# A change to a kernel

A Trainium2 kernel in Tile for eight cores. Each change is traced through the code before it is run; then its result is given, and at the end why.

## The inputs

From the reference program:

~~~python
kernel_name = 'mk_conv_attn_hybrid_d2_conv_nchw256_r4_436eb7'
~~~

The reference program's inputs, by name, type and shape, before any split over the cores:

~~~text
x: bfloat16 [16, 64, 16, 16]
L0_conv_W1: bfloat16 [64, 64]
L0_conv_b1: bfloat16 [64]
L0_conv_Wl: bfloat16 [9, 256, 128]
L0_conv_bl: bfloat16 [9, 128]
L0_conv_Wr: bfloat16 [9, 256, 128]
L0_conv_Wf: bfloat16 [128, 256]
L0_conv_bf: bfloat16 [256]
L0_conv_W2: bfloat16 [64, 64]
L0_conv_b2: bfloat16 [64]
L1_attn_W_in: bfloat16 [64, 256]
L1_attn_b_in: bfloat16 [256]
L1_attn_W_conv: bfloat16 [128, 128]
L1_attn_b_conv: bfloat16 [128]
L1_attn_A_log: bfloat16 [128, 16]
L1_attn_W_bc: bfloat16 [128, 32]
L1_attn_b_bc: bfloat16 [32]
L1_attn_W_dt: bfloat16 [128, 128]
L1_attn_b_dt: bfloat16 [128]
L1_attn_W_out: bfloat16 [128, 64]
L1_attn_b_out: bfloat16 [64]
L1_ffn_Wr: bfloat16 [64, 8]
L1_ffn_br: bfloat16 [8]
L1_ffn_ln_g: bfloat16 [8, 64]
L1_ffn_ln_b: bfloat16 [8, 64]
L1_ffn_W1: bfloat16 [8, 64, 256]
L1_ffn_b1: bfloat16 [8, 256]
L1_ffn_W2: bfloat16 [8, 256, 64]
L1_ffn_b2: bfloat16 [8, 64]
~~~

## The kernel

This version passes the check below.

~~~python
import contextlib
import ml_dtypes
import numpy as np
import concourse.bass as bass
import concourse.tile as tile
from concourse import mybir
F = mybir.ActivationFunctionType
A = mybir.AluOpType
BF = mybir.dt.bfloat16
F32 = mybir.dt.float32
EDGES = [("A", "B"), ("B", "A"), ("A", "C"), ("C", "A"), ("B", "C"), ("C", "B"), ("A", "A"), ("B", "B"), ("C", "C")]
NODES = {"A": (0, 32), "B": (32, 48), "C": (48, 64)}
TYPES = "ABC"
def input_shard_spec():
    return {"x": (("core_a", "core_b", "hbm"), None, None, None)}
def const_tables():
    eye = np.eye(128, dtype=np.float32)
    M = np.zeros((128, 134), np.float32)
    mask = np.zeros((128, 134), np.float32)
    ind9 = np.zeros((128, 128), np.float32)
    for b in range(2):
        M[np.arange(64), 64 * b + np.arange(64)] = 1
        mask[64 * b : 64 * b + 64, 64 * b : 64 * b + 64] = 1
        for ti, t in enumerate(TYPES):
            lo, hi = NODES[t]
            M[lo:hi, 128 + 2 * ti + b] = 1.0 / (hi - lo)
            mask[64 * b : 64 * b + 64, 128 + 2 * ti + b] = 1
            for i, e in enumerate(EDGES):
                if e[1] == t:
                    ind9[i, 64 * b + lo : 64 * b + hi] = 1
    pair = np.kron(np.eye(64), np.full((2, 2), 0.5)).astype(np.float32)
    bd = np.kron(np.eye(2), np.full((64, 64), 1.0 / 64)).astype(np.float32)
    bd0 = np.zeros((128, 128), np.float32)
    bd0[0:64] = 1.0 / 64
    cent = eye - bd
    Ez = np.zeros((128, 248), np.float32)
    Ez[np.arange(128), 120 + np.arange(128) // 16] = 1
    diag8 = np.tile(np.eye(8, dtype=np.float32).reshape(1, 64), (128, 1))
    S = np.zeros((128, 16, 8, 16), np.float32)
    for k in range(128):
        S[k, k // 8, k % 8, :] = 1
    b16 = lambda v: np.ascontiguousarray(v.reshape(128, -1).astype(ml_dtypes.bfloat16))
    raw = lambda v: np.ascontiguousarray(v).view(ml_dtypes.bfloat16)
    t1 = dict(pair=raw(pair), ident=b16(eye), M=b16(M), mask=b16(mask))
    t4 = dict(cent=b16(cent))
    t5 = dict(ind9=b16(ind9))
    t2 = dict(bd=b16(bd), bd0=b16(bd0), Ez=b16(Ez), diag8=b16(diag8))
    t3 = dict(S=b16(S))
    out = []
    for t in (t1, t2, t3, t4, t5):
        pos, cols = {}, 0
        for k, v in t.items():
            pos[k] = (cols, cols + v.shape[1])
            cols += v.shape[1]
        out.append((np.concatenate(list(t.values()), axis=1), pos))
    return out
def kernel(tc, ins, outs):
    nc = tc.nc
    out = outs[0]
    (c1v, c1p), (c2v, c2p), (c3v, c3p), (c4v, _), (c5v, _) = const_tables()
    with (
        tc.sbuf_pool(name="w", bufs=1) as wp,
        tc.sbuf_pool(name="s", bufs=2) as sp,
        tc.sbuf_pool(name="c", bufs=3) as cp,
        tc.sbuf_pool(name="a", bufs=12) as ap_,
        tc.psum_pool(name="big", bufs=3) as pbig,
        tc.psum_pool(name="mm", bufs=2) as pmm,
        tc.psum_pool(name="y", bufs=3) as py,
    ):
        def mm(dt=F32):
            return pmm.tile([128, 512], dt, name="mm")
        def big():
            return pbig.tile([128, 2, 256], F32, name="big")
        def W(shape, name, dt=BF):
            return wp.tile(shape, dt, name=name)
        ordered = contextlib.ExitStack()
        ordered.enter_context(tc.manual_schedule())
        q = nc.sync
        g = nc.gpsimd
        dup = lambda ap, n: ap.unsqueeze(0).broadcast_to([2, *n])
        half = lambda t: t[:]
        x = W([128, 256], "x")
        q.dma_start(out=x[:], in_=ins["x"][:].rearrange("b c h w -> (b c) (h w)"))
        c1 = W(list(c1v.shape), "c1")
        q.dma_start(out=c1[:], in_=nc.inline_tensor(c1v, "const_table_1")[:])
        w1d = W([128, 64], "w1d")
        q.dma_start(out=w1d[:], in_=dup(ins["L0_conv_W1"][:], [64, 64]))
        nc.scalar.preload_act_table_set("natural_log_exp_and_others")
        w1T = W([128, 129], "w1T")
        nc.vector.memset(w1T[64:128, :], 0.0)
        g.dma_start(out=w1T[0:64, 128:129], in_=ins["L0_conv_b1"][:].unsqueeze(1))
        wr = W([128, 9, 2, 128], "wr")
        for t in range(3):
            q.dma_start(out=wr[:, 3 * t : 3 * t + 3], in_=ins["L0_conv_Wr"][3 * t : 3 * t + 3].rearrange("i (p j) h -> p i j h", j=2))
        wl = W([128, 9, 2, 128], "wl")
        for t in range(3):
            q.dma_start(out=wl[:, 3 * t : 3 * t + 3], in_=ins["L0_conv_Wl"][3 * t : 3 * t + 3].rearrange("i (p j) h -> p i j h", j=2))
        w2bd = W([128, 128], "w2bd")
        nc.vector.memset(w2bd[:], 0.0)
        for b in range(2):
            r = slice(64 * b, 64 * b + 64)
            q.dma_start(out=w2bd[r, r], in_=ins["L0_conv_W2"][:])
        cent = W([128, 128], "cent")
        q.dma_start(out=cent[:], in_=nc.inline_tensor(c4v, "const_table_4")[:])
        cent = cent[:]
        wz = W([128, 512], "wz")
        nc.vector.memset(wz[:], 0.0)
        wf = W([128, 256], "wf")
        q.dma_start(out=wf[:], in_=ins["L0_conv_Wf"][:])
        bl = W([9, 128], "bl")
        g.dma_start(out=bl[:], in_=ins["L0_conv_bl"][:])
        ind9 = W([9, 128], "ind9")
        g.dma_start(out=ind9[:], in_=nc.inline_tensor(c5v[0:9], "const_table_5")[:])
        bfr = W([1, 256], "bfr")
        g.dma_start(out=bfr[:], in_=ins["L0_conv_bf"][:].unsqueeze(0))
        b2col = W([128, 1], "b2col")
        g.dma_start(out=b2col[:], in_=dup(ins["L0_conv_b2"][:].unsqueeze(1), [64, 1]))
        ones = W([1, 256], "ones")
        nc.vector.memset(ones[:], 1.0)
        epsb = W([128, 1], "epsb", F32)
        nc.vector.memset(epsb[:], 1e-5)
        vec = W([32, 128], "vec")
        nc.vector.memset(vec[:], 0.0)
        wfu = W([128, 2, 128], "wfu")
        nc.gpsimd.memset(wfu[:], 0.0)
        wing = W([128, 2, 128], "wing")
        nc.vector.memset(wing[:], 0.0)
        R = W([128, 2, 72], "R")
        nc.vector.memset(R[:], 0.0)
        win = W([128, 256], "win")
        q.dma_start(out=win[:], in_=dup(ins["L1_attn_W_in"][:], [64, 256]))
        wconv = W([128, 128], "wconv")
        q.dma_start(out=wconv[:], in_=ins["L1_attn_W_conv"][:])
        c2 = W(list(c2v.shape), "c2")
        q.dma_start(out=c2[:], in_=nc.inline_tensor(c2v, "const_table_2")[:])
        wdt = W([128, 128], "wdt")
        q.dma_start(out=wdt[:], in_=ins["L1_attn_W_dt"][:])
        wbc = W([128, 32], "wbc")
        q.dma_start(out=wbc[:], in_=ins["L1_attn_W_bc"][:])
        lgb = W([16, 64], "lgb")
        q.dma_start(out=lgb[0:8, :], in_=ins["L1_ffn_ln_g"][:])
        q.dma_start(out=lgb[8:16, :], in_=ins["L1_ffn_ln_b"][:])
        w1f = W([64, 8, 256], "w1f")
        q.dma_start(out=w1f[:], in_=ins["L1_ffn_W1"][:].rearrange("e d h -> d e h"))
        b1f = W([8, 256], "b1f")
        q.dma_start(out=b1f[:], in_=ins["L1_ffn_b1"][:])
        wrt = W([64, 8], "wrt")
        q.dma_start(out=wrt[:], in_=ins["L1_ffn_Wr"][:])
        brr = W([1, 8], "brr")
        q.dma_start(out=brr[:], in_=ins["L1_ffn_br"][:].unsqueeze(0))
        wout = W([128, 64], "wout")
        q.dma_start(out=wout[:], in_=ins["L1_attn_W_out"][:])
        woT = W([64, 129], "woT")
        q.dma_start(out=woT[:, 128:129], in_=ins["L1_attn_b_out"][:].unsqueeze(1))
        bo = W([1, 72], "bo")
        q.dma_start(out=bo[:, 0:64], in_=ins["L1_attn_b_out"][:].unsqueeze(0))
        c3 = W(list(c3v.shape), "c3")
        q.dma_start(out=c3[:], in_=nc.inline_tensor(c3v, "const_table_3")[:])
        w2f = W([128, 8, 2, 64], "w2f")
        q.dma_start(out=w2f[:], in_=ins["L1_ffn_W2"][:].rearrange("e (p j) d -> p e j d", j=2))
        b2f = W([8, 64], "b2f")
        q.dma_start(out=b2f[:], in_=ins["L1_ffn_b2"][:])
        g.dma_start(out=vec[0:16, :], in_=ins["L1_attn_A_log"][:].rearrange("(g c) n -> g (c n)", c=8))
        g.dma_start(out=vec[16:18, :], in_=ins["L1_attn_b_in"][:].rearrange("(a b) -> a b", a=2))
        g.dma_start(out=vec[18:19, :], in_=ins["L1_attn_b_conv"][:].unsqueeze(0))
        g.dma_start(out=vec[19:20, :], in_=ins["L1_attn_b_dt"][:].unsqueeze(0))
        g.dma_start(
            out=vec[20:22, :].rearrange("k (c n) -> k c n", n=16),
            in_=ins["L1_attn_b_bc"][:].rearrange("(k n) -> k n", k=2).unsqueeze(1).broadcast_to([2, 8, 16]),
        )
        part1 = lambda k: c1[:, c1p[k][0] : c1p[k][1]]
        part2 = lambda k: c2[:, c2p[k][0] : c2p[k][1]]
        pair = part1("pair").bitcast(F32)
        ident, M, mask = part1("ident"), part1("M"), part1("mask")
        bd, bd0, Ez, diag8 = (part2(k) for k in ("bd", "bd0", "Ez", "diag8"))
        S = c3[:].rearrange("p (g m) -> p g m", g=16)
        junk = py.tile([128, 512], F32, name="yp")
        def warm(n, cols=512):
            for _ in range(n):
                nc.tensor.matmul(junk[:, 0:cols], wz[:, 0:128], wz[:, 0:cols], start=True, stop=True)
        warm(5)
        warm(2, 256)
        warm(1, 128)
        st = W([128, 6], "st", F32)
        nc.vector.bn_stats(st[:], x[:])
        mv = W([128, 2], "mv", F32)
        nc.vector.bn_aggr(mv[:], st[:])
        nc.vector.scalar_tensor_tensor(mv[:, 1:2], mv[:, 0:1], mv[:, 0:1], mv[:, 1:2], A.mult, A.add)
        pw1 = mm(BF)
        pg = mm()
        nc.tensor.matmul(pg[:, 0:2], pair, mv[:], start=True, stop=True)
        nc.tensor.transpose(pw1[0:64, 0:128], w1d[:], ident)
        nc.scalar.copy(w1T[0:64, 0:128], pw1[0:64, 0:128])
        pxc = big()
        pxcv = pxc[:, 0, :]
        warm(2, 256)
        pw1b = big()
        nc.tensor.matmul(pw1b[:, 0, 0:134], w1T[:, 0:128], M, start=True, stop=True)
        pb1 = big()
        nc.tensor.matmul(pb1[0:1, 0, 0:134], w1T[:, 128:129], M, start=True, stop=True)
        po = py.tile([128, 512], F32, name="yp")
        warm(3, 256)
        gm = W([128, 2], "gm", F32)
        nc.vector.tensor_copy(gm[:], pg[:, 0:2])
        gv = W([128, 1], "gv", F32)
        nc.vector.scalar_tensor_tensor(gv[:], gm[:, 0:1], gm[:, 0:1], gm[:, 1:2], A.mult, A.subtract)
        gr = W([128, 1], "gr", F32)
        nc.scalar.activation(gr[:], gv[:], F.Ln, bias=epsb[:], scale=-1.0)
        nc.scalar.activation(gr[:], gr[:], F.Exp, scale=-0.5)
        w1bd = W([128, 134], "w1bd")
        nc.vector.tensor_mul(w1bd[:], pw1b[:, 0, 0:134], mask)
        b1row = W([1, 134], "b1row")
        nc.scalar.copy(b1row[:], pb1[0:1, 0, 0:134])
        xn = W([128, 256], "xn")
        nc.vector.tensor_scalar(xn[:], x[:], gm[:, 0:1], gr[:], A.subtract, A.mult)
        xv = xn[:].rearrange("p (f j) -> p j f", j=2)
        hf = W([128, 2, 134], "hf")
        phs = []
        for j in range(2):
            ph = mm()
            nc.tensor.matmul(ph[:, 0:134], xv[:, j, :], w1bd[:], start=True, stop=False)
            nc.tensor.matmul(ph[:, 0:134], ones[:, 0:128], b1row[:], start=False, stop=True)
            (nc.vector.tensor_copy if j == 0 else nc.scalar.copy)(hf[:, j, :], ph[:, 0:134])
        ov = po[:, 0:128].rearrange("p (b n) -> p b n", b=2)
        nc.tensor.matmul(po[:, 0:128], bl[:], ind9[:], start=True, stop=False)
        pf = big()
        nc.tensor.matmul(pf[:, 0, :], ones[:, 0:128], bfr[:], start=True, stop=False)
        for i, (src, dst) in enumerate(EDGES):
            lo, hi = NODES[dst]
            for j in range(2):
                nc.tensor.matmul(
                    ov[:, :, lo:hi], wr[:, i, j, :],
                    hf[:, j, 0:128].rearrange("p (b n) -> p b n", b=2)[:, :, lo:hi],
                    start=False, stop=False,
                )
        for i, (src, dst) in enumerate(EDGES):
            lo, hi = NODES[dst]
            m = 128 + 2 * TYPES.index(src)
            for j in range(2):
                nc.tensor.matmul(
                    ov[:, :, lo:hi], wl[:, i, j, :],
                    hf[:, j, m : m + 2].unsqueeze(2).broadcast_to([128, 2, hi - lo]),
                    start=False, stop=(i == 8 and j == 1),
                )
        pw2 = mm(BF)
        nc.tensor.transpose(pw2[:, 0:128], w2bd[:], ident)
        w2T = W([128, 128], "w2T")
        nc.vector.tensor_copy(w2T[:], pw2[:, 0:128])
        orl = W([128, 128], "orl")
        nc.scalar.activation(orl[:], po[:, 0:128], F.Relu, scale=1.0 / 3)
        pT2 = mm(BF)
        nc.tensor.transpose(pT2[:, 0:128], win[:, 0:128], ident)
        winT = W([128, 128], "winT")
        nc.vector.tensor_copy(winT[:], pT2[:, 0:128])
        nc.tensor.matmul(pf[:, 0, :], orl[:], wf[:], start=False, stop=True)
        pw2c = mm()
        nc.tensor.matmul(pw2c[:, 0:128], w2T[:], cent, start=True, stop=True)
        w2c = W([128, 128], "w2c")
        nc.scalar.copy(w2c[:], pw2c[:, 0:128])
        of = W([128, 256], "of")
        nc.vector.tensor_copy(of[:], pf[:, 0, :])
        b2bc = b2col[:, 0:1].broadcast_to([128, 256])
        nc.tensor.matmul(pxcv, cent, x[:], start=True, stop=False)
        nc.tensor.matmul(pxcv, cent, b2bc, start=False, stop=False)
        nc.tensor.matmul(pxcv, w2c[:], of[:], start=False, stop=True)
        pT = mm(BF)
        nc.tensor.transpose(pT[:, 0:32], vec[:], ident[0:32, 0:32])
        vt = W([128, 32], "vt", F32)
        binb = W([128, 1], "binb")
        nc.vector.tensor_copy(binb[:], pT[:, 16:17])
        nc.vector.tensor_copy(vt[:], pT[:, 0:32])
        pwf = mm()
        nc.tensor.matmul(pwf[:, 0:128], winT[:], wconv[:], start=True, stop=True)
        nc.tensor.matmul(pwf[:, 128:129], wconv[:], binb[:], start=True, stop=True)
        for b in range(2):
            r = slice(64 * b, 64 * b + 64)
            nc.vector.tensor_copy(wfu[r, b, :], pwf[r, 0:128])
            nc.gpsimd.tensor_copy(wing[r, b, :], win[r, 128:256])
        sq = W([128, 256], "sq")
        nc.scalar.activation(sq[:], pxcv, F.Square)
        aneg = W([128, 16], "aneg", F32)
        nc.scalar.activation(aneg[:], vt[:, 0:16], F.Exp)
        xcb = W([128, 256], "xcb")
        nc.vector.tensor_copy(xcb[:], pxcv)
        bfu = W([128, 2], "bfu", F32)
        nc.vector.tensor_add(bfu[:, 0:1], pwf[:, 128:129], vt[:, 18:19])
        nc.vector.tensor_scalar(bfu[:, 1:2], bfu[:, 0:1], -1.0, None, A.mult)
        warm(1)
        pvv = big()
        nc.tensor.matmul(pvv[:, 0, :], bd0, sq[:], start=True, stop=True)
        warm(2)
        pz0 = big()
        nc.tensor.matmul(pz0[:, 0, :], wfu[:, 0, :], xcb[:], start=True, stop=True)
        lr = W([128, 2, 256], "lr", F32)
        nc.scalar.activation(lr[:, 0, :], pvv[:, 0, :], F.Ln, bias=epsb[:])
        nc.scalar.activation(lr[:, 0, :], lr[:, 0, :], F.Exp, scale=-0.5)
        nc.tensor.matmul(pvv[:, 1, :], bd, sq[:], start=True, stop=True)
        tch = W([128, 256], "tch")
        pt = py.tile([128, 512], F32, name="yp")
        nc.tensor.matmul(pt[:, 0:256], ident, x[:], start=True, stop=False)
        nc.tensor.matmul(pt[:, 0:256], ident, b2bc, start=False, stop=False)
        nc.tensor.matmul(pt[:, 0:256], w2bd[:], of[:], start=False, stop=True)
        warm(2)
        xl = W([128, 256], "xl")
        wbr = W([128, 2, 8, 16], "wbr")
        nc.gpsimd.tensor_copy(wbr[:], wbc[:].rearrange("p (k n) -> p k n", k=2).unsqueeze(2).broadcast_to([128, 2, 8, 16]))
        w1a = W([128, 8, 256], "w1a")
        nc.gpsimd.memset(w1a[64:128], 0.0)
        xas = [W([128, 256], f"xa{b}") for b in range(2)]
        for b in range(2):
            nc.gpsimd.memset(xas[b][64:128, :], 0.0)
            nc.gpsimd.memset(xas[b][64:65, :], 1.0)
        nvt = W([128, 32], "nvt", F32)
        xc = W([128, 2, 256], "xc")
        dt = W([128, 2, 256], "dt")
        u = W([128, 2, 256], "u")
        gate = W([128, 2, 256], "gate")
        bcs = [[W([128, 256], f"bc{b}{k}") for k in range(2)] for b in range(2)]
        uss = [W([128, 16, 256], f"us{b}") for b in range(2)]
        wo = W([128, 72], "wo")
        brb = W([128, 8], "brb", F32)
        lgbT = W([64, 16], "lgbT", F32)
        b30 = W([128, 1], "b30", F32)
        def sigmoid(src, nbias, shape, name):
            e = sp.tile(shape, F32, name=name)
            nc.scalar.activation(e[:], src, F.Exp, bias=nbias, scale=-1.0)
            nc.scalar.activation(e[:], e[:], F.Ln, bias=1.0)
            nc.scalar.activation(e[:], e[:], F.Exp, scale=-1.0)
            return e
        def front_a(b):
            if b == 0:
                z = W([128, 256], "z0", F32)
                nc.vector.tensor_mul(z[:], pz0[:, 0, :], lr[:, 0, :])
            else:
                pz = big()
                nc.tensor.matmul(pz[:, 0, :], wfu[:, b, :], xl[:], start=True, stop=True)
                z = pz[:, 0, :]
            e = sigmoid(z[:] if b == 0 else z, bfu[:, 1:2], [128, 256], "sg")
            yield
            nc.vector.scalar_tensor_tensor(xc[:, b, :], z[:] if b == 0 else z, bfu[:, 0:1], e[:], A.add, A.mult)
        def front_b(b):
            pdt, pbc = big(), big()
            nc.tensor.matmul(pdt[:, 0, :], wdt[:], xc[:, b, :], start=True, stop=True)
            if b == 0:
                pdt2 = py.tile([128, 512], F32, name="yp")
                nc.tensor.matmul(pdt2[:, 0:256], wdt[:], xc[:, b, :], start=True, stop=True)
            for k in range(2):
                nc.tensor.matmul(pbc[:, k, :], wbr[:, k].rearrange("p c n -> p (c n)"), xc[:, b, :], start=True, stop=True)
            e2 = sp.tile([128, 256], F32, name="sp")
            nc.scalar.activation(e2[:], pdt[:, 0, :], F.Exp, bias=vt[:, 19:20])
            nc.scalar.activation(e2[:], e2[:], F.Ln, bias=1.0)
            m30 = sp.tile([128, 256], F32, name="m30")
            if b == 0:
                for k in range(2):
                    nc.scalar.activation(bcs[b][k][:], pbc[:, k, :], F.Identity, bias=vt[:, 20 + k : 21 + k])
                nc.scalar.copy(tch[:], pt[:, 0:256])
                nc.vector.tensor_scalar(m30[:], pdt2[:, 0:256], vt[:, 19:20], 30.0, A.add, A.max)
                nc.vector.memset(dt[:, b, 0:1], 1e30)
                nc.vector.tensor_tensor(dt[:, b, 1:256], e2[:, 1:256], m30[:, 1:256], A.min)
                nc.vector.scalar_tensor_tensor(u[:, b, 0:1], e2[:, 0:1], m30[:, 0:1], xc[:, b, 0:1], A.min, A.mult)
                nc.vector.tensor_mul(u[:, b, 1:256], dt[:, b, 1:256], xc[:, b, 1:256])
            else:
                nc.scalar.activation(m30[:], pdt[:, 0, :], F.Relu, bias=b30[:])
                for k in range(2):
                    nc.scalar.activation(bcs[b][k][:], pbc[:, k, :], F.Identity, bias=vt[:, 20 + k : 21 + k])
                yield
                nc.vector.scalar_tensor_tensor(dt[:, b, :], m30[:], 30.0, e2[:], A.add, A.min)
                yield
                nc.vector.tensor_mul(u[:, b, :], dt[:, b, :], xc[:, b, :])
            for gi in range(4 if b == 0 else 0, 16):
                nc.sync.dma_start(out=uss[b][:, gi, :], in_=u[8 * gi : 8 * gi + 8, b, :].unsqueeze(1).broadcast_to([8, 16, 256]))
            if b == 1:
                yield
                nc.vector.memset(dt[:, b, 0:1], 1e30)
        def gates_a():
            pgt = big()
            for b in range(2):
                nc.tensor.matmul(pgt[:, b, :], wing[:, b, :], xl[:], start=True, stop=True)
            e = sigmoid(pgt[:], nvt[:, 17:18], [128, 2, 256], "sgg")
            yield
            nc.vector.scalar_tensor_tensor(gate[:], pgt[:], vt[:, 17:18], e[:], A.add, A.mult)
        def prep_a():
            pl = mm(BF)
            nc.tensor.transpose(pl[0:64, 0:16], lgb[:], ident[0:16, 0:16])
            nc.vector.tensor_scalar(lgbT[:, 0:8], pl[0:64, 0:8], (1.0 + 1e-5) ** -0.5, None, A.mult)
            nc.vector.tensor_copy(lgbT[:, 8:16], pl[0:64, 8:16])
            nc.vector.tensor_scalar(nvt[:], vt[:], -1.0, None, A.mult)
            nc.vector.tensor_scalar(aneg[:], aneg[:], -1.0, None, A.mult)
            nc.vector.tensor_scalar(b30[:], vt[:, 19:20], -30.0, None, A.add)
        def prep_w1(es):
            for e in es:
                nc.vector.tensor_scalar(w1a[0:64, e, :], w1f[:, e, :], lgbT[:, e : e + 1], None, A.mult)
        def prep_b():
            zb = W([64, 8, 8], "zb")
            nc.gpsimd.tensor_mul(zb[:], diag8[0:64, :].rearrange("p (e k) -> p e k", e=8), lgbT[:, 8:16].unsqueeze(2).broadcast_to([64, 8, 8]))
            pr = mm()
            c64 = cent[0:64, 0:64]
            nc.tensor.matmul(pr[0:64, 0:8], c64, wrt[:], start=True, stop=True)
            nc.tensor.matmul(pr[64:128, 0:8], c64, wrt[:], start=True, stop=True)
            nc.tensor.matmul(pr[:, 8:16], ones[:, 0:128], brr[:], start=True, stop=True)
            pwT = mm(BF)
            nc.tensor.transpose(pwT[0:64, 0:128], wout[:], ident)
            nc.scalar.copy(R[0:64, 0, 64:72], pr[0:64, 0:8])
            nc.scalar.copy(R[64:128, 1, 64:72], pr[64:128, 0:8])
            nc.scalar.copy(brb[:], pr[:, 8:16])
            nc.scalar.copy(woT[:, 0:128], pwT[0:64, 0:128])
            yield
            pbb = mm()
            nc.tensor.matmul(pbb[0:8, 0:256], ident[0:8, 0:8], b1f[:], start=True, stop=False)
            for e in range(8):
                nc.tensor.matmul(pbb[0:8, 0:256], zb[:, e, :], w1f[:, e, :], start=False, stop=(e == 7))
            b1e = W([8, 256], "b1e")
            nc.scalar.copy(b1e[:], pbb[0:8, 0:256])
            nc.sync.dma_start(out=w1a[64:65, :, :], in_=b1e[:])
            yield
            pwo = mm()
            nc.tensor.matmul(pwo[:, 0:8], woT[:, 0:128], R[0:64, 0, 64:72], start=True, stop=True)
            nc.tensor.matmul(pwo[0:1, 8:16], woT[:, 128:129], R[0:64, 0, 64:72], start=True, stop=True)
            nc.scalar.copy(wo[:, 64:72], pwo[:, 0:8])
            nc.scalar.copy(bo[:, 64:72], pwo[0:1, 8:16])
            yield
        mines = [W([128, 256], f"mine{b}") for b in range(2)]
        nc.gpsimd.tensor_copy(R[0:64, 0, 0:64], ident[0:64, 0:64])
        nc.gpsimd.tensor_copy(R[64:128, 1, 0:64], ident[64:128, 64:128])
        nc.gpsimd.tensor_copy(wo[:, 0:64], wout[:])
        yps, a_, bb_ = {}, {}, {}
        fl = lambda t: t[:].rearrange("p k t -> p (k t)")
        four = lambda t: fl(t).rearrange("p (g t) -> p g t", g=4)
        POOL_BB = (3, 6, 8, 11, 14)
        a1 = W([128, 2, 16, 128], "a1", F32)
        h1 = W([128, 16, 128], "h1")
        a0 = W([128, 16], "a0", F32)
        cy = W([128, 16], "cy", F32)
        tss = [slice(128 * i, 128 * i + 128) for i in range(2)]
        def split(s):
            return (s - 8) // 4, 4 * (s % 4)
        def decay(s):
            b, c = divmod(s, 8)
            pa = big()
            for k in (0, 1, 0, 1) if s > 1 else (0, 1):
                nc.tensor.matmul(pa[:, k, :], S[:, 2 * c + k, :], dt[:, b, :], start=True, stop=True)
            if b == 0:
                a_[s] = ap_.tile([128, 2, 256], F32, name="a")
            for k in range(2):
                gi = 2 * c + k
                sc = aneg[:, gi : gi + 1]
                if b == 0:
                    nc.scalar.activation(a_[s][:, k, :], pa[:, k, :], F.Exp, scale=sc)
                else:
                    nc.scalar.activation(a1[:, :, gi, :], pa[:, k, :].rearrange("p (h t) -> p h t", h=2), F.Exp, scale=sc)
        def drive(s):
            b, c = divmod(s, 8)
            bb = cp.tile([128, 2, 256], BF, name="bb", bufs=6)
            eng = nc.gpsimd if s in POOL_BB else nc.vector
            if s < 2:
                brep = bcs[b][0][:].unsqueeze(1).broadcast_to([128, 2, 256])
                pu = mm()[:].rearrange("p (k t) -> p k t", k=2)
                for k in range(2):
                    nc.tensor.matmul(pu[:, k, :], S[:, 2 * c + k, :], u[:, b, :], start=True, stop=True)
                for k in (0, 1) if s == 0 else (slice(0, 2),):
                    nc.vector.tensor_mul(bb[:, k], pu[:, k], brep[:, k])
            elif b == 0:
                brep = bcs[b][0][:].unsqueeze(1).broadcast_to([128, 2, 256])
                eng.tensor_mul(bb[:], uss[b][:, 2 * c : 2 * c + 2, :], brep)
            else:
                h, g0 = split(s)
                brep = bcs[b][0][:, tss[h]].unsqueeze(1).broadcast_to([128, 4, 128])
                eng.tensor_mul(four(bb), uss[b][:, g0 : g0 + 4, tss[h]], brep)
            bb_[s] = bb
        hs = {}
        def scan(s):
            bb = fl(bb_.pop(s))
            op = nc.vector.tensor_tensor_scan
            if s < 8:
                h = cp.tile([128, 2, 256], BF, name="h")
                a = fl(a_.pop(s))
                for r in (slice(0, 256), slice(256, 512)) if s == 0 else (slice(0, 512),):
                    op(fl(h)[:, r], a[:, r], bb[:, r], 0.0, A.mult, A.add)
                hs[s] = h[:]
                return
            half, g0 = split(s)
            h = h1[:, g0 : g0 + 4, :] if half == 0 else four(cp.tile([128, 2, 256], BF, name="h"))
            op(h.rearrange("p g t -> p (g t)"), a1[:, half, g0 : g0 + 4, :].rearrange("p g t -> p (g t)"), bb, 0.0, A.mult, A.add)
            hs[s] = h
        def carry_a():
            nc.gpsimd.tensor_copy(a0[:], a1[:, 1, :, 0])
            nc.gpsimd.memset(a1[:, 1, :, 0], 0.0)
        def carry_b(lo, hi):
            nc.vector.tensor_mul(cy[:, lo:hi], a0[:, lo:hi], h1[:, lo:hi, 127])
        def carry_c(s):
            h, g0 = split(s)
            c0 = four(bb_[s])[:, :, 0]
            nc.vector.tensor_add(c0, c0, cy[:, g0 : g0 + 4])
        hcs = {}
        def read(s):
            b, c = divmod(s, 8)
            hc = cp.tile([128, 2, 256], BF, name="hc", bufs=6)
            eng = nc.vector if s == 15 else nc.gpsimd
            if b == 0:
                eng.tensor_mul(hc[:], hs.pop(s), bcs[b][1][:].unsqueeze(1).broadcast_to([128, 2, 256]))
            else:
                h, g0 = split(s)
                eng.tensor_mul(four(hc), hs.pop(s), bcs[b][1][:, tss[h]].unsqueeze(1).broadcast_to([128, 4, 128]))
            hcs[s] = hc
        def gather(s):
            hc = hcs.pop(s)
            if s < 8:
                key, g0, n, w = 0, 2 * s, 2, 256
                src = hc[:]
            else:
                h, g0 = split(s)
                key, n, w, src = 1 + h, 4, 128, four(hc)
            if g0 == 0:
                yps[key] = py.tile([128, 512], F32, name="yp")
            for k in range(n):
                gi = g0 + k
                nc.tensor.matmul(yps[key][:, 0:w], Ez[:, 120 - 8 * gi : 248 - 8 * gi], src[:, k, :], start=(gi == 0), stop=(gi == 15))
        eps = 1e-5
        eps2 = W([128, 1], "eps2", F32)
        nc.gpsimd.memset(eps2[:], eps * eps / (1.0 + eps))
        mh = W([128, 2], "mh", F32)
        nc.gpsimd.memset(mh[:], -0.5)
        epk = W([128, 2], "epk", F32)
        nc.gpsimd.memset(epk[:, 0:1], eps * eps / (1.0 + eps))
        nc.gpsimd.memset(epk[:, 1:2], eps)
        def warm2(n):
            for _ in range(n):
                t = big()
                nc.tensor.matmul(t[:].rearrange("p k t -> p (k t)"), wz[:, 0:128], wz[:], start=True, stop=True)
        b8 = lambda t: t.unsqueeze(2).broadcast_to([128, 2, 8])
        class Ffn:
            def __init__(self, b):
                self.b, self.r = b, slice(64 * b, 64 * b + 64)
                self.phs, self.hes, self.pyes, self.pes = {}, {}, {}, {}
            def head(self):
                self.p2 = mm()[:, 0:144].rearrange("p (i d) -> p i d", i=2)
                for i in range(2):
                    nc.tensor.matmul(self.p2[:, i, :], tch[:, tss[i]], R[:, self.b, :], start=(i == 0), stop=False)
                    nc.tensor.matmul(self.p2[:, i, :], ones[:, 0:128], bo[:], start=False, stop=False)
            def tokens(self):
                yg = sp.tile([128, 256], BF, name="yg")
                nc.vector.tensor_mul(yg[:], yps[self.b][:, 0:256], gate[:, self.b, :])
                for i in range(2):
                    nc.tensor.matmul(self.p2[:, i, :], yg[:, tss[i]], wo[:], start=False, stop=(i == 1))
            def stats(self):
                s6 = sp.tile([128, 2, 6], F32, name="s6")
                self.mv2 = sp.tile([128, 2, 2], F32, name="mv2")
                for i in range(2):
                    nc.vector.bn_stats(s6[:, i, :], self.p2[:, i, 0:64])
                for i in range(2):
                    nc.vector.bn_aggr(self.mv2[:, i, :], s6[:, i, :])
                self.rs = sp.tile([128, 2, 2], F32, name="rs")
                var = self.mv2[:, :, 1]
                if self.b == 0:
                    nc.scalar.activation(self.rs[:, 0, :], var, F.Ln, bias=eps2[:])
                    nc.scalar.activation(self.rs[:, 1, :], var, F.Ln, bias=epsb[:])
                    nc.scalar.activation(self.rs[:], self.rs[:], F.Exp, scale=-0.5)
                    nc.scalar.preload_act_table_set("gelu_and_others")
                else:
                    vv = sp.tile([128, 2, 2], F32, name="vv")
                    nc.vector.tensor_tensor(vv[:], var.unsqueeze(1).broadcast_to([128, 2, 2]), epk[:].unsqueeze(2).broadcast_to([128, 2, 2]), A.add)
                    for k in range(2):
                        nc.gpsimd.tensor_tensor(self.rs[:, k, :], vv[:, k, :], mh[:], A.pow)
            def norm(self):
                xt = sp.tile([128, 2, 64], BF, name="xt")
                px = pbig.tile([128, 1024], BF, name="big")
                mv2, rs, p2 = self.mv2, self.rs, self.p2
                xa = xas[self.b]
                if self.b == 0:
                    nmr = sp.tile([128, 2], F32, name="nmr")
                    nc.vector.scalar_tensor_tensor(nmr[:], mv2[:, :, 0], -1.0, rs[:, 0, :], A.mult, A.mult)
                for i in range(2):
                    if self.b == 0:
                        nc.scalar.activation(xt[:, i, :], p2[:, i, 0:64], F.Identity, bias=nmr[:, i : i + 1], scale=rs[:, 0, i : i + 1])
                    else:
                        nc.vector.tensor_scalar(xt[:, i, :], p2[:, i, 0:64], mv2[:, i, 0:1], rs[:, 0, i : i + 1], A.subtract, A.mult)
                    nc.tensor.transpose(px[0:64, tss[i]], xt[:, i, :], ident)
                self.tb = sp.tile([128, 2, 64], BF, name="tb")
                nc.scalar.copy(self.tb[:], p2[:, :, 0:64])
                if self.b == 0:
                    nc.scalar.copy(xa[0:64, :], px[0:64, 0:256])
                else:
                    nc.vector.tensor_copy(xa[0:64, :], px[0:64, 0:256])
            def route(self):
                self.lg = sp.tile([128, 2, 8], F32, name="lg")
                self.m8 = sp.tile([128, 2, 8], F32, name="m8")
                for i in range(2):
                    nc.vector.scalar_tensor_tensor(self.lg[:, i, :], self.p2[:, i, 64:72], self.rs[:, 1, i : i + 1], brb[:], A.mult, A.add)
                for i in range(2):
                    nc.vector.max(self.m8[:, i, :], self.lg[:, i, :])
                self.df = sp.tile([128, 2], F32, name="df")
                nc.vector.tensor_sub(self.df[:], self.m8[:, :, 0], self.m8[:, :, 1])
                self.wt = sp.tile([128, 2, 8], F32, name="wt")
                self.wa = sp.tile([128, 2, 8], F32, name="wa")
                nc.vector.tensor_tensor(self.wa[:], self.lg[:], b8(self.m8[:, :, 1]), A.is_ge)
                nc.vector.tensor_tensor(self.wt[:], self.lg[:], b8(self.m8[:, :, 0]), A.is_ge)
            def tanh(self):
                self.th = sp.tile([128, 2], F32, name="th")
                nc.scalar.activation(self.th[:], self.df[:], F.Tanh, scale=0.5)
            def w2(self):
                self.w2s = sp.tile([128, 2], F32, name="w2s")
                nc.scalar.activation(self.w2s[:], self.th[:], F.Copy, bias=0.5, scale=-0.5)
            def weights(self):
                wt, wa = self.wt, self.wa
                self.wtb = wtb = sp.tile([128, 2, 8], BF, name="wtb")
                self.wT = sp.tile([8, 256], BF, name="wT")
                nc.vector.tensor_mul(wa[:], wa[:], b8(self.w2s[:]))
                nc.vector.tensor_mul(wt[:], wt[:], b8(self.th[:]))
                nc.vector.tensor_add(wtb[:], wt[:], wa[:])
                nc.vector.tensor_add(wt[:], wt[:], wa[:])
            def weights_t(self):
                pwt = pbig.tile([128, 1024], BF, name="big") if self.b == 0 else pmm.tile([128, 1024], BF, name="mm")
                for i in range(2):
                    nc.tensor.transpose(pwt[0:8, tss[i]], self.wtb[:, i, :], ident)
                (nc.scalar.copy if self.b == 0 else nc.vector.tensor_copy)(self.wT[:], pwt[0:8, 0:256])
            def hidden(self, e):
                self.phs[e] = big()
                for j in (0, 1, 0, 1) if self.b == 0 and e < 4 else (0, 1):
                    nc.tensor.matmul(self.phs[e][:, j, :], w1a[:, e, :].rearrange("p (f j) -> p j f", j=2)[:, j, :], xas[self.b][:], start=True, stop=True)
            def residual(self):
                self.pfin = mm()
                for i in range(2):
                    nc.tensor.matmul(self.pfin[self.r, tss[i]], self.tb[:, i, :], ident, start=(i == 0), stop=False)
            def gelu(self, e):
                self.hes[e] = cp.tile([128, 2, 256], BF, name="he", bufs=6)
                nc.scalar.activation(self.hes[e][:], self.phs.pop(e)[:], F.Gelu)
            def down(self, es, k):
                y = self.pyes[k] = py.tile([128, 2, 2, 64], F32, name="yp")
                for n, e in enumerate(es):
                    he = self.hes.pop(e)
                    for i in range(2):
                        for j in range(2):
                            nc.tensor.matmul(y[:, i, n, :], he[:, j, tss[i]], w2f[:, e, j, :], start=(n == 0 and i == 0 and j == 0), stop=(e == es[-1] and i == 1 and j == 1))
                    yield
            def weigh(self, es, k):
                n, e = len(es), es[0]
                self.pes[k] = cp.tile([128, 2, 2, 64], BF, name="pe", bufs=5)
                nc.vector.tensor_mul(self.pes[k][:, :, 0:n, :], self.pyes.pop(k)[:, :, 0:n, :], self.wt[:, :, e : e + n].unsqueeze(3).broadcast_to([128, 2, n, 64]))
            def total(self, es, k, last=False):
                pe = self.pes.pop(k)
                for i in range(2):
                    for m in range(len(es)):
                        nc.tensor.matmul(self.pfin[self.r, tss[i]], pe[:, i, m, :], ident, start=False, stop=(last and i == 1 and m == len(es) - 1))
            def bias(self):
                nc.tensor.matmul(self.pfin[self.r, 0:256], b2f[:], self.wT[:], start=False, stop=False)
            def done(self):
                (nc.vector.tensor_copy if self.b == 0 else nc.scalar.copy)(mines[self.b][self.r, :], self.pfin[self.r, 0:256])
        class Half:
            def __init__(self, h):
                self.h, self.t = h, tss[h]
                self.phs, self.hes, self.pyes, self.pes = {}, {}, {}, {}
            def tokens(self):
                if self.h == 0:
                    sh["p2"] = mm()
                p2 = self.p2 = sh["p2"][:, 72 * self.h : 72 * self.h + 72]
                nc.tensor.matmul(p2, tch[:, self.t], R[:, 1, :], start=True, stop=False)
                nc.tensor.matmul(p2, ones[:, 0:128], bo[:], start=False, stop=False)
                yg = sp.tile([128, 128], BF, name="ygh")
                nc.vector.tensor_mul(yg[:], yps[1 + self.h][:, 0:128], gate[:, 1, self.t])
                nc.tensor.matmul(p2, yg[:], wo[:], start=False, stop=True)
            def stats(self):
                s6 = sp.tile([128, 6], F32, name="s6h")
                self.mv2 = sp.tile([128, 2], F32, name="mv2h")
                nc.vector.bn_stats(s6[:], self.p2[:, 0:64])
                nc.vector.bn_aggr(self.mv2[:], s6[:])
                self.rs = sp.tile([128, 2], F32, name="rsh")
                vv = sp.tile([128, 2], F32, name="vvh")
                nc.vector.tensor_tensor(vv[:], self.mv2[:, 1:2].broadcast_to([128, 2]), epk[:], A.add)
                nc.gpsimd.tensor_tensor(self.rs[:], vv[:], mh[:], A.pow)
            def norm(self):
                xt = sp.tile([128, 64], BF, name="xth")
                px = pbig.tile([128, 1024], BF, name="big")
                nc.vector.tensor_scalar(xt[:], self.p2[:, 0:64], self.mv2[:, 0:1], self.rs[:, 0:1], A.subtract, A.mult)
                nc.tensor.transpose(px[0:64, 0:128], xt[:], ident)
                (nc.scalar.copy if self.h == 0 else nc.vector.tensor_copy)(xas[1][0:64, self.t], px[0:64, 0:128])
            def keep(self):
                self.tb = sp.tile([128, 64], BF, name="tbh")
                nc.scalar.copy(self.tb[:], self.p2[:, 0:64])
            def route(self):
                lg = sp.tile([128, 8], F32, name="lgh")
                m8 = sp.tile([128, 8], F32, name="m8h")
                nc.vector.scalar_tensor_tensor(lg[:], self.p2[:, 64:72], self.rs[:, 1:2], brb[:], A.mult, A.add)
                nc.vector.max(m8[:], lg[:])
                self.df = sp.tile([128, 1], F32, name="dfh")
                nc.vector.tensor_sub(self.df[:], m8[:, 0:1], m8[:, 1:2])
                self.wt = sp.tile([128, 8], F32, name="wth")
                self.wa = sp.tile([128, 8], F32, name="wah")
                nc.vector.tensor_scalar(self.wa[:], lg[:], m8[:, 1:2], None, A.is_ge)
                nc.vector.tensor_scalar(self.wt[:], lg[:], m8[:, 0:1], None, A.is_ge)
            def tanh(self):
                self.th = sp.tile([128, 1], F32, name="thh")
                nc.scalar.activation(self.th[:], self.df[:], F.Tanh, scale=0.5)
            def weights(self):
                w2s = sp.tile([128, 1], F32, name="w2h")
                nc.vector.tensor_scalar(w2s[:], self.th[:], -0.5, 0.5, A.mult, A.add)
                nc.vector.tensor_scalar(self.wa[:], self.wa[:], w2s[:], None, A.mult)
                nc.vector.scalar_tensor_tensor(self.wt[:], self.wt[:], self.th[:], self.wa[:], A.mult, A.add)
                self.wtb = sp.tile([128, 8], BF, name="wtbh")
                nc.vector.tensor_copy(self.wtb[:], self.wt[:])
            def hidden(self, p):
                t = self.phs[p] = big()
                for n in range(2):
                    for j in range(2):
                        nc.tensor.matmul(t[:, n, tss[j]], w1a[:, 2 * p + n, :].rearrange("p (f j) -> p j f", j=2)[:, j, :], xas[1][:, self.t], start=True, stop=True)
            def gelu(self, p):
                self.hes[p] = cp.tile([128, 2, 256], BF, name="he", bufs=6)
                nc.scalar.activation(self.hes[p][:], self.phs.pop(p)[:], F.Gelu)
            def down(self, ps, p):
                if p == ps[0]:
                    self.pyes[ps] = py.tile([128, 8, 64], F32, name="yp")
                y, he = self.pyes[ps], self.hes.pop(p)
                for n in range(2):
                    for j in range(2):
                        nc.tensor.matmul(y[:, 2 * (p - ps[0]) + n, :], he[:, n, tss[j]], w2f[:, 2 * p + n, j, :], start=(p == ps[0] and n == 0 and j == 0), stop=(p == ps[-1] and n == 1 and j == 1))
            def weigh(self, ps):
                n, e = 2 * len(ps), 2 * ps[0]
                self.pes[ps] = cp.tile([128, 4, 64], BF, name="peh", bufs=5)
                nc.vector.tensor_mul(self.pes[ps][:, 0:n, :], self.pyes.pop(ps)[:, 0:n, :], self.wt[:, e : e + n].unsqueeze(2).broadcast_to([128, n, 64]))
            def residual(self):
                if self.h == 0:
                    sh["pfin"] = mm()
                nc.tensor.matmul(sh["pfin"][64:128, self.t], self.tb[:], ident, start=(self.h == 0), stop=False)
            def total(self, ps, last=False):
                pe = self.pes.pop(ps)
                n = 2 * len(ps)
                for m in range(n):
                    nc.tensor.matmul(sh["pfin"][64:128, self.t], pe[:, m, :], ident, start=False, stop=(last and m == n - 1))
        sh = {}
        def bias1(halves):
            pwt = pmm.tile([128, 1024], BF, name="mm")
            for f in halves:
                nc.tensor.transpose(pwt[0:8, f.t], f.wtb[:], ident)
            wT = sp.tile([8, 256], BF, name="wT")
            nc.vector.tensor_copy(wT[:], pwt[0:8, 0:256])
            nc.tensor.matmul(sh["pfin"][64:128, 0:256], b2f[:], wT[:], start=False, stop=False)
        def finish(gn):
            for _ in gn:
                pass
        fa = [front_a(0), front_a(1)]
        fb = [front_b(0), front_b(1)]
        ga, pb = gates_a(), prep_b()
        next(fa[0])
        prep_a()
        nc.scalar.activation(lr[:, 1, :], pvv[:, 1, :], F.Ln, bias=epsb[:])
        nc.scalar.activation(lr[:, 1, :], lr[:, 1, :], F.Exp, scale=-0.5)
        nc.gpsimd.tensor_mul(xl[:], xcb[:], lr[:, 1, :])
        next(pb)
        warm(4)
        prep_w1(range(0, 3))
        finish(fa[0])
        prep_w1(range(3, 8))
        finish(fb[0])
        warm(2)
        decay(0)
        drive(0)
        decay(1)
        next(fa[1])
        warm(2)
        scan(0)
        drive(1)
        decay(2)
        f0, fh = Ffn(0), [Half(0), Half(1)]
        p, q_ = fh
        def fill(s):
            if s == 0:
                next(pb)
                decay(3)
                next(pb)
            elif s == 1:
                finish(fa[1])
                decay(4)
            elif s == 2:
                next(fb[1])
                decay(5)
            elif s == 3:
                decay(6)
                next(fb[1])
            elif s == 4:
                finish(fb[1])
                decay(7)
                next(ga)
            elif s == 5:
                decay(8)
            elif s == 6:
                decay(9)
                decay(10)
                finish(ga)
            elif s in (7, 8):
                decay(2 * s - 3)
                decay(2 * s - 2)
            elif s == 9:
                decay(15)
                f0.head()
                f0.tokens()
            elif s == 11:
                f0.route()
                warm2(6)
                f0.norm()
                f0.hidden(0)
                f0.hidden(1)
                f0.residual()
                f0.gelu(0)
                f0.tanh()
                f0.w2()
                f0.hidden(2)
            elif s == 12:
                f0.gelu(1)
                f0.hidden(3)
                d0 = f0.down((0, 1), 0)
                next(d0)
                next(d0)
                f0.gelu(2)
                f0.hidden(4)
                f0.gelu(3)
                f0.hidden(5)
            elif s == 13:
                d0 = f0.down((2, 3), 1)
                next(d0)
                next(d0)
                f0.gelu(4)
                f0.hidden(6)
                f0.gelu(5)
                f0.hidden(7)
                f0.gelu(6)
                f0.gelu(7)
        ahead = {8: (12,), 9: (9, 13), 10: (10,), 12: (15,)}
        for s in range(16):
            if 0 < s < 8 and 2 < s + 1 < 8 and s + 1 not in POOL_BB:
                drive(s + 1)
            for k in ahead.get(s, ()):
                drive(k)
            if s == 0:
                drive(2)
            elif s == 4:
                next(fb[1])
            elif s == 10:
                carry_a()
            elif 12 <= s:
                carry_c(s)
                if s == 12:
                    carry_b(12, 16)
            if s == 15:
                p.stats()
            if s:
                scan(s)
            if s == 10:
                carry_b(0, 12)
                f0.stats()
            if s + 2 in POOL_BB and s != 9:
                drive(s + 2)
            read(s)
            if s == 14:
                p.tokens()
            if s >= 9:
                gather(s - 2)
            fill(s)
            if 2 <= s < 9:
                gather(s - 2)
            if s == 9:
                warm2(2)
            if s == 9:
                drive(11)
        gather(14)
        gather(15)
        f0.weights()
        pairs = [(0, 1), (2, 3), (4, 5), (6, 7)]
        p.norm()
        p.keep()
        q_.tokens()
        p.hidden(0)
        p.hidden(1)
        p.gelu(0)
        f0.weigh(pairs[0], 0)
        f0.weights_t()
        p.gelu(1)
        finish(f0.down(pairs[2], 2))
        q_.stats()
        f0.total(pairs[0], 0)
        p.hidden(2)
        p.gelu(2)
        p.route()
        p.tanh()
        q_.norm()
        p.hidden(3)
        p.gelu(3)
        q_.hidden(0)
        q_.keep()
        f0.weigh(pairs[1], 1)
        finish(f0.down(pairs[3], 3))
        f0.total(pairs[1], 1)
        f0.bias()
        q_.hidden(1)
        q_.gelu(0)
        f0.weigh(pairs[2], 2)
        q_.route()
        q_.tanh()
        f0.weigh(pairs[3], 3)
        f0.total(pairs[2], 2)
        q_.hidden(2)
        q_.gelu(1)
        p.weights()
        q_.weights()
        f0.total(pairs[3], 3, True)
        f0.done()
        L, H, H2, H3 = (0, 1), (2, 3), (2,), (3,)
        p.residual()
        p.down(L, 0)
        p.down(L, 1)
        q_.residual()
        q_.hidden(3)
        q_.gelu(2)
        p.weigh(L)
        p.down(H, 2)
        p.down(H, 3)
        bias1(fh)
        q_.gelu(3)
        p.weigh(H)
        p.total(L)
        q_.down(L, 0)
        q_.down(L, 1)
        p.total(H)
        q_.weigh(L)
        q_.down(H2, 2)
        q_.total(L)
        q_.weigh(H2)
        q_.down(H3, 3)
        q_.total(H2)
        q_.weigh(H3)
        q_.total(H3, True)
        nc.scalar.copy(mines[1][64:128, :], sh["pfin"][64:128, 0:256])
        ordered.close()
        every = [W([128, 8, 256], f"every{b}") for b in range(2)]
        ov = out[:].rearrange("(r b) c h w -> b c r (h w)", r=8)
        for b in range(2):
            r = slice(64 * b, 64 * b + 64)
            with tc.collective(replica_groups=[list(range(8))], shared_outs=[every[b][r]], sems=1) as cc:
                (recv,) = cc.sems
                inc = cc.remote_dma_broadcast_einops(every[b][r], mines[b][r, :], remote_sem=recv, repeat="R p f -> S p R f")
                cc.wait_inc(recv, inc, acquire=[every[b][r]])
            nc.sync.dma_start(out=ov[b], in_=every[b][r])
~~~

## The check

Each version is built for the chip and then run in the instruction-level simulator with its race detector on. The run must end, and the outputs must be finite and agree with the reference within bounds. A version can fail by a data race, a semaphore race, a deadlock, NaN or inf, wrong values, a read of memory that it has not written, or a refusal by the build. The simulator fills memory that was never written with NaN and refuses most reads of bytes that still belong to an earlier tile. Tile gives a tile its slot at its first write; tiles of one tag take their slots in the order in which the code first writes them, while other ready work may be reordered; a deadlock over slots is found when the kernel is built.

## Change 1, to the kernel above

~~~diff
--- before.py
+++ after.py
@@ -426,7 +426,7 @@
         yps, a_, bb_ = {}, {}, {}
         fl = lambda t: t[:].rearrange("p k t -> p (k t)")
         four = lambda t: fl(t).rearrange("p (g t) -> p g t", g=4)
-        POOL_BB = (3, 6, 8, 11, 14)
+        POOL_BB = (3, 6, 8, 12, 14)
         a1 = W([128, 2, 16, 128], "a1", F32)
         h1 = W([128, 16, 128], "h1")
         a0 = W([128, 16], "a0", F32)
@@ -763,20 +763,20 @@
         p, q_ = fh
         def fill(s):
             if s == 0:
-                next(pb)
+                finish(fa[1])
                 decay(3)
                 next(pb)
             elif s == 1:
-                finish(fa[1])
+                next(fb[1])
                 decay(4)
+                next(pb)
             elif s == 2:
                 next(fb[1])
                 decay(5)
             elif s == 3:
+                finish(fb[1])
                 decay(6)
-                next(fb[1])
             elif s == 4:
-                finish(fb[1])
                 decay(7)
                 next(ga)
             elif s == 5:
@@ -791,10 +791,17 @@
             elif s == 9:
                 decay(15)
                 f0.head()
+                drive(10)
                 f0.tokens()
+            elif s == 10:
+                drive(11)
+                carry_b(0, 12)
+                f0.stats()
+                warm2(5)
             elif s == 11:
+                carry_b(12, 16)
                 f0.route()
-                warm2(6)
+                warm2(4)
                 f0.norm()
                 f0.hidden(0)
                 f0.hidden(1)
@@ -804,6 +811,7 @@
                 f0.w2()
                 f0.hidden(2)
             elif s == 12:
+                drive(15)
                 f0.gelu(1)
                 f0.hidden(3)
                 d0 = f0.down((0, 1), 0)
@@ -823,30 +831,25 @@
                 f0.hidden(7)
                 f0.gelu(6)
                 f0.gelu(7)
-        ahead = {8: (12,), 9: (9, 13), 10: (10,), 12: (15,)}
         for s in range(16):
             if 0 < s < 8 and 2 < s + 1 < 8 and s + 1 not in POOL_BB:
                 drive(s + 1)
-            for k in ahead.get(s, ()):
-                drive(k)
             if s == 0:
                 drive(2)
-            elif s == 4:
+            elif s == 3:
                 next(fb[1])
-            elif s == 10:
-                carry_a()
+            elif s == 9:
+                drive(9)
+                drive(13)
             elif 12 <= s:
                 carry_c(s)
-                if s == 12:
-                    carry_b(12, 16)
             if s == 15:
                 p.stats()
             if s:
                 scan(s)
-            if s == 10:
-                carry_b(0, 12)
-                f0.stats()
-            if s + 2 in POOL_BB and s != 9:
+            if s == 9:
+                carry_a()
+            if s + 2 in POOL_BB:
                 drive(s + 2)
             read(s)
             if s == 14:
@@ -858,8 +861,6 @@
                 gather(s - 2)
             if s == 9:
                 warm2(2)
-            if s == 9:
-                drive(11)
         gather(14)
         gather(15)
         f0.weights()
~~~

### Trace

1. The diff, hunk by hunk.
- `POOL_BB` becomes (3, 6, 8, 12, 14). This moves `drive(11)` to the vector engine and `drive(12)` to gpsimd, and changes which s the `s + 2 in POOL_BB` line fires for. Tag "bb", 6 slots.
- `fill(0..4)`: the steps of `fa[1]`, `fb[1]` and `pb` move. Touches PSUM tags "big" and "mm", and `xc`, `dt`, `u`, `bcs`, `wo`, `w1a`.
- `fill(9..11)`: `drive(10)`, `drive(11)`, `carry_b` and `f0.stats` move in; `warm2` counts change. Touches `cy`, `h1`, `a0`, "bb", "big".
- `fill(12)`: `drive(15)` moves in.
- Loop: `ahead` is removed; the `fb[1]` step moves from s=4 to s=3; `drive(9)`, `drive(13)` run at s=9; `carry_a()` moves from s=10 (before the scan) to s=9 (after the scan). Touches `a1`, `a0`.
- Tail of the loop: the `drive(11)` at s=9 goes.

2. Front generators. `front_a(1)` has one yield. `next(fa[1])` runs before the loop and writes `pz`; `finish(fa[1])` now runs in `fill(0)` and writes `xc[:, 1, :]`. `front_b(1)` yields after `bcs`, after `dt`, and after the `uss` DMAs. Its steps now run at `fill(1)`, `fill(2)`, s=3 before the scan, and `fill(3)` (the last one does `memset(dt[:, b, 0:1], 1e30)`). `xc` is written at `fill(0)`, before the first reader `wdt` matmul at `fill(1)`. `u` is formed at s=3, before the memset at `fill(3)`, so u at t=0 uses the true dt. The first consumer of `dt[:, 1]` through `S` is `decay(8)` at `fill(5)`, later than both. Order holds.

3. "big" over these steps, 3 slots. Does `pz` stay open across too many tiles? Between its write and `finish(fa[1])` only `decay(2)` takes a tile, since `finish` now precedes `decay(3)`. `pdt` and `pbc` at `fill(1)` are both fully read before the first yield (`e2`, `m30`, `bcs`). Nothing is left holding a slot.

4. `prep_b`. The second step runs at `fill(0)` (`b1e`, DMA into `w1a[64:65]`), the third at `fill(1)` (`wo[:, 64:72]`, `bo[:, 64:72]`). Each reads its "mm" tile before yielding. `wo` and `bo` are first used by `f0.head`/`f0.tokens` at `fill(9)`, so the move is early enough.

5. "bb" by hand, 6 slots; live set after each s. Before the loop: 0 scanned, 1 live. s=0: {1,2}. s=1: scan 1, `drive(3)`: {2,3}. s=2: {3}. s=3: `drive(4)`, scan 3: {4}. s=4: 5, scan 4, 6: {5,6}. s=5: {6}. s=6: 7, scan 6, 8: {7,8}. s=7: {8}. s=8: empty. s=9: 9, 13, scan 9, then 10 in `fill(9)`: {13,10}. s=10: scan 10, 12 (since 12 is in `POOL_BB`), 11 in `fill(10)`: {13,12,11}. s=11: scan 11, 13 is not in `POOL_BB`: {13,12}. s=12: scan 12, 14, and 15 in `fill(12)`: {13,14,15}. s=13 to 15 drain it. Each index is driven exactly once and before its scan, and never are more than 6 live. A slot deadlock is excluded here. `uss[1]` is sent at s=3 and first used by `drive(8)` at s=6, so its data has a writer.

6. The carry. `carry_a` is:
`nc.gpsimd.tensor_copy(a0[:], a1[:, 1, :, 0])` then `nc.gpsimd.memset(a1[:, 1, :, 0], 0.0)`.
It reads all sixteen groups of half 1 at t=0 of that half. Who has written them by s=9? For b=1, `decay(s)` has c = s − 8 and writes `a1[:, :, gi, :]` for gi = 2c and 2c+1, both halves.
- `fill(5)`: `decay(8)`, groups 0, 1.
- `fill(6)`: `decay(9)`, `decay(10)`, groups 2 to 5.
- `fill(7)`: `decay(11)`, `decay(12)`, groups 6 to 9.
- `fill(8)`: `decay(13)`, `decay(14)`, groups 10 to 13.
- `fill(9)`: `decay(15)`, groups 14, 15.

7. Question: does `carry_a` at s=9 come before `decay(15)`? In the loop body at s=9 the order is `drive(9)`, `drive(13)`, `scan(9)`, `if s == 9: carry_a()`, `read(9)`, `gather(7)`, and only then `fill(9)` with `decay(15)`. So the copy reads `a1[:, 1, 14:16, 0]` with no earlier writer in program order. `a1` is a `W` tile in a `bufs=1` pool, and no other instruction writes those groups: there is no memset of `a1`, and the memset in `carry_a` comes after the copy. Dependencies follow program order, so `decay(15)` is a later write that waits for the copy; it cannot supply its data. In the old code `carry_a` ran at s=10, after `fill(9)`. The read is of bytes never written, on every schedule.

8. What follows. `a0[:, 14:16]` would take the NaN fill. In addition `decay(15)` writes nonzero decay over the zeros that the memset put in groups 14 and 15 at t=0, so the reset there is lost too. `carry_b(12, 16)` in `fill(11)` multiplies `a0[:, 12:16]` into `cy`, and `carry_c(15)` (split(15) = (1, 12), groups 12 to 15) adds it into `bb`. The NaN would therefore reach `scan(15)` and the output if nothing stopped the run earlier.

9. Remaining scan operands. `scan(8)` to `scan(11)` use half 0, groups 4·(s%4) onward: `scan(9)` needs groups 4 to 7 (written by `fill(7)`), `scan(10)` 8 to 11 (by `fill(8)`), and `scan(11)` 12 to 15, after `decay(15)`. `carry_b(0, 12)` in `fill(10)` reads `h1` groups 0 to 11, written by scans 8, 9 and 10. `carry_b(12, 16)` in `fill(11)` follows `scan(11)`. `carry_c(12)` finds `bb_[12]`, driven at s=10, and `cy[:, 0:4]`. These are in order.

10. Token path. `f0.tokens` at `fill(9)` reads `yps[0]`, completed by `gather(7)` just before, and `gate`, finished at `fill(6)`. `f0.stats` at `fill(10)` follows it, and `f0.route` at `fill(11)` follows that. `drive(12)` on gpsimd reads only SBUF (`uss`, `bcs`), so the engine change is legal; the Trainium skill's PSUM page bars gpsimd only from PSUM. The `warm2` tiles are written and freed with no reader. No further fault appears.

11. Weighing. The `carry_a` read ahead of `decay(15)` is certain and is met at s=9, before any output exists. NaN in the output and the lost zeros are its consequences; E is the neighbouring label, but the primary fault is the read of never-written `a1` bytes. The forecast is failure by an uninitialised read.

Verdict before the run: it reads memory that it has not written, or goes out of bounds (chance of passing: 3 in 100).

### Result

The version read memory that it had not written, or went out of bounds.

~~~text
concourse.bass_interp.WorkerFailure: Worker process crashed during simulation: 1 (exit code 1), 2 (exit code 1), 3 (exit code 1), 4 (exit code 1), 5 (exit code 1), 6 (exit code 1), 7 (exit code 1), 8 (exit code 1)
Worker 1 raised RuntimeError: Attempt to read data for sbuf tensor a1_385 (id: 86) accessed memory that's partially uninitialized
(The other workers' errors are in this exception's `raised`, and on stderr.)
~~~

## Trying a fix

Step 7 found this fault: `a1_385` in worker 1's message is the `a1` tile, which `carry_a` reads at s=9 too early. A repair must put both its instructions after `decay(15)`; the spot directly behind it in `fill(9)` keeps the carry at s=9.

~~~diff
--- before.py
+++ after.py
@@ -791,4 +791,5 @@
             elif s == 9:
                 decay(15)
+                carry_a()
                 f0.head()
                 drive(10)
@@ -848,6 +849,4 @@
             if s:
                 scan(s)
-            if s == 9:
-                carry_a()
             if s + 2 in POOL_BB:
                 drive(s + 2)
~~~

All sixteen groups of half 1 are now written before the copy, and the zeros outlive `decay(15)`. The first `carry_b` at s=10 and `scan(12)` still come later. The move adds no tile, and `decay(15)` waits for nothing that Pool issues after the carry. The remaining risk is a second fault in the moved generators or the new `drive` order that the early stop hid; their order and slot counts hold on paper, so a pass is likely. Chance of passing: 93 in 100.

The patched version passed the check.

The pass confirms that `carry_a()` behind `decay(15)` ends the early read of `a1`, and that no second fault met the simulator; the patched version was not run on a chip. The patch cures the fault. It gives up only the carry's place ahead of `read(9)` and `fill(9)`, and the carry stays at s=9. The old place at s=10, before `scan(10)`, would serve too. The moved generator steps were not tested alone.

## Why change 1 failed

The deciding rule comes from the code and the message: a later write cannot supply an earlier read, so a copy of a whole slice needs the writer of every group ahead of it. `a1` has no other initialiser. In the first kernel `carry_a()` stood at s=10, one trip after `fill(9)`, and that order alone protected the copy and the zeros.

A chip would be harmed too, by the code (not run): `a0` would take stale bytes for groups 14 and 15, and `decay(15)` would overwrite their zeros at t=0 of half 1, so the flat scan would carry state across those group boundaries.

The trace in hindsight. Steps 6 and 7 decided it, and both recount as stated from the code. The live "bb" sets of step 5 and the generator steps recount too. The second effect in step 8, the zeros lost in groups 14 and 15, is real in the code; the patched version does not have it, since there the memset follows `decay(15)`. Its pass, with the generator moves and the `drive` order kept, bears out steps 2 to 5, 9 and 10 as a whole, under the simulator only. No step rested on left-out lines.

To carry over. When a whole-buffer read or reset is moved earlier in an unrolled loop, tabulate which trip writes each slice and check that the last writer's call, including one inside a helper that runs later in the same trip, still comes first.
